# A change to a kernel

A Trainium2 kernel in raw Bass. Each change is traced through the code before it is run; then its result is given, and at the end why.

## The inputs

From the reference program:

~~~python
kernel_name = 'mk_adj_preln_d2_adj_512_702b9b'
_drawn_inputs = setup_inputs
def setup_inputs(seed: int = 0):
    np.random.seed(seed)
    _w = jnp.asarray
    def _rec_inputs():
        import jax
        import jax.numpy as jnp
        _gk = jax.random.key(seed)
        x = -0.0002928 + 1 * jax.random.normal(jax.random.fold_in(_gk, 1), (4096, 512), jnp.float32)
        _w = (1.0 + jnp.arange(4096, dtype=jnp.float32)) ** -0.5
        _w = _w / _w.mean()
        _pij = jnp.clip(0.00195312 * _w[:, None] * _w[None, :], 0.0, 1.0)
        _a = jax.random.uniform(jax.random.fold_in(_gk, 2), (4096, 4096)) < _pij
        _af = _a.astype(jnp.float32)
        adj = _af
        return x, adj
    x, adj = _rec_inputs()
    def _L0_gnn_setup():
        import jax, jax.numpy as jnp
        import numpy as np
        N = 8192
        D_IN = 512
        D_OUT = 512
        NEG_BIG = -9000000000000000.0
        key = jax.random.key(seed)
        kx, ka, kw, kb, kn, ke = jax.random.split(key, 6)
        x = jax.random.normal(kx, (N, D_IN), dtype=jnp.float32)
        adj = (jax.random.uniform(ka, (N, N)) > 0.9).astype(jnp.float32)
        stdv = 1.0 / np.sqrt(D_OUT)
        weight = jax.random.uniform(kw, (D_IN, D_OUT), minval=-stdv, maxval=stdv, dtype=jnp.float32)
        bias = jax.random.uniform(kb, (D_OUT,), minval=-stdv, maxval=stdv, dtype=jnp.float32)
        node_w = jax.random.uniform(kn, (D_IN, 1), minval=-1.0, maxval=1.0, dtype=jnp.float32)
        stdv_e = 1.0 / np.sqrt(D_IN)
        edge_w = jax.random.uniform(ke, (D_IN, D_IN), minval=-stdv_e, maxval=stdv_e, dtype=jnp.float32)
        return {'x': x, 'adj': adj, 'weight': weight, 'bias': bias, 'node_w': node_w, 'edge_w': edge_w}
    _L0_gnn_all = _L0_gnn_setup()
    _L0_gnn_in = {k: v for k, v in _L0_gnn_all.items() if k in ('weight', 'bias', 'node_w', 'edge_w', )}
    del _L0_gnn_all
    def _L1_gnn_setup():
        import jax, jax.numpy as jnp
        import numpy as np
        key = jax.random.key(seed)
        k1, k2, k3 = jax.random.split(key, 3)
        N, D_in, D_out = (8192, 512, 512)
        features = jax.random.normal(k1, (N, D_in), dtype=jnp.float32)
        adj = jax.random.uniform(k2, (N, N), dtype=jnp.float32)
        limit = float(np.sqrt(6.0 / (D_in + D_out)))
        weight = jax.random.uniform(k3, (D_in, D_out), dtype=jnp.float32, minval=-limit, maxval=limit)
        return {'features': features, 'adj': adj, 'weight': weight}
    _L1_gnn_all = _L1_gnn_setup()
    _L1_gnn_in = {k: v for k, v in _L1_gnn_all.items() if k in ('weight', )}
    del _L1_gnn_all
    return {
        "x": x,
        "adj": adj,
        "L0_gnn_weight": _L0_gnn_in["weight"],
        "L0_gnn_bias": _L0_gnn_in["bias"],
        "L0_gnn_node_w": _L0_gnn_in["node_w"],
        "L0_gnn_edge_w": _L0_gnn_in["edge_w"],
        "L1_gnn_weight": _L1_gnn_in["weight"],
    }
def setup_inputs(seed=0):
    import zlib
    import numpy as np
    out = dict(_drawn_inputs(seed))
    spreads = {}
    factors = {'L0_gnn_weight': 29.767, 'L0_gnn_node_w': 28.863, 'L0_gnn_edge_w': 35.327}
    for name, (base, spread) in spreads.items():
        noise = np.random.default_rng([zlib.crc32(name.encode()), seed]).standard_normal(out[name].shape)
        drawn = base * np.exp(spread * noise) if base else spread * noise
        out[name] = jnp.asarray(drawn.astype(out[name].dtype))
    for name, factor in factors.items():
        out[name] = (out[name] * factor).astype(out[name].dtype)
    return out
~~~

## The kernel

This version passes the check below. Parts that the changes do not touch are left out, as marked.

~~~python
from contextlib import ExitStack
import concourse.bass as bass
from concourse import mybir
import numpy as np
P = 128
N, D = 4096, 512
TILES = N // P
KD = D // P
CW = 512
CHUNKS = N // CW
BPC = CW // P
GT = 4
GROUPS = TILES // GT
EPS = 1e-5
NEG_BIG = -9000000000000000.0
H_SCALE = 64.0
W_SCALE = 64.0
G_SCALE = 8.0
S_SCALE = 16.0
# ... lines 20 to 25 stand in the diff
    engine.wait_ge(semaphore, value)
def build_program(nc, x, adj, weight, bias, node_w, edge_w, weight1, out):
    f32, f16 = mybir.dt.float32, mybir.dt.float16
# ... lines 29 to 34 stand in the diff
    adj_tiles = adj.rearrange("(t p) n -> t p n", p=P)
    out_tiles = out.rearrange("(t p) d -> t p d", p=P)
    with ExitStack() as ctx:
        def sb(name, shape, dt):
            return ctx.enter_context(nc.sbuf_tensor(name, shape, dt))
        def sem(name):
            return ctx.enter_context(nc.semaphore(name))
        gT_hi = sb("gT_hi", [P, KD, N], f16)
        gT_lo = sb("gT_lo", [P, KD, N], f16)
        s_hi = sb("s_hi", [P, TILES, D], f16)
        s_lo = sb("s_lo", [P, TILES, D], f16)
        probs = sb("probs", [P, N], f32)
        adj_sb = sb("adj_sb", [P, 2, N], f32)
        w1_hl = sb("w1_hl", [P, 2, KD, D], f16)
# ... lines 49 to 55 stand in the diff
        bias_sb = sb("bias_sb", [P, D], f32)
        ident = sb("ident", [P, P], f32)
# ... lines 58 to 61 left out
        logits = sb("logits", [P, TILES], f32)
        node_att = sb("node_att", [P, TILES], f32)
# ... lines 64 to 68 left out
        stats = sb("stats", [P, GT, 6], f32)
        moments = sb("moments", [P, GT, 2], f32)
# ... lines 71 to 73 left out
        rstd = sb("rstd", [P, GT], f32)
        chunk_max = sb("chunk_max", [P, CHUNKS], f32)
        row_max = sb("row_max", [P, 1], f32)
        neg_max = sb("neg_max", [P, 1], f32)
        chunk_sum = sb("chunk_sum", [P, 2, CHUNKS], f32)
        row_sum = sb("row_sum", [P, 1], f32)
        row_rec = sb("row_rec", [P, 1], f32)
        row_fac = sb("row_fac", [P, 1], f32)
        edge_hl = shared[:, 0:4096].rearrange("p (h k n) -> p h k n", h=2, k=KD)
        w_hl = shared[:, 4096:8192].rearrange("p (h k n) -> p h k n", h=2, k=KD)
        hT = probs[:, :].bitcast(f16).rearrange("p (s h k n) -> p s h k n", s=2, h=2, k=KD)
        xg = adj_sb[:, 0, :].rearrange("p (s t d) -> p s t d", s=2, t=GT)
        hg = adj_sb[:, 1, :].rearrange("p (s t d) -> p s t d", s=2, t=GT)
        stage_edge = s_lo[:, 24:32, :].rearrange("p a b -> p (a b)").bitcast(f32)
# ... lines 88 to 96 stand in the diff
                    s_hi[:, :, :].rearrange("p j d -> p (j d)").rearrange("p (t n) -> p t n", t=GT)]
        x1_grp = probs[:, :].rearrange("p (s t d) -> p s t d", s=2, t=GT)
        out_grp = s_lo[:, :, :].rearrange("p j d -> p (j d)").bitcast(f32).rearrange(
            "p (s t d) -> p s t d", s=4, t=GT)
        banks = ctx.enter_context(nc.psum_tensor("banks", [P, 8, 512], f32))
        hT_ps = [banks[:, b, :] for b in (0, 1)]
        g_ps = [banks[:, b, :] for b in (2, 3)]
        s_ps = [banks[:, b, :] for b in (4, 5)]
        node_ps = banks[:, 6, :]
        score_ps = [banks[:, b, :] for b in (0, 1)]
# ... lines 107 to 114 stand in the diff
        weight_in = sem("weight_in")
        w1_in = sem("w1_in")
# ... lines 117 to 121 left out
        stats_made = sem("stats_made")
# ... lines 123 to 140 left out
        adj_in = [[sem("adj_in00"), sem("adj_in01")], [sem("adj_in10"), sem("adj_in11")]]
        x_in = sem("x_in")
        xb_made = sem("xb_made")
        g_cur_made = sem("g_cur_made")
# ... lines 145 to 150 stand in the diff
        pT_done = sem("pT_done")
        pT_hi_made = sem("pT_hi_made")
        pT_lo_made = sem("pT_lo_made")
        att_done = sem("att_done")
        adjT_done = sem("adjT_done")
        adjT_made = sem("adjT_made")
# ... lines 157 to 159 left out
        x1_out = sem("x1_out")
        h1_made = sem("h1_made")
        h1T_done = sem("h1T_done")
        h1T_hi_made = sem("h1T_hi_made")
        h1T_lo_made = sem("h1T_lo_made")
        y_done = sem("y_done")
        y_hi_made = sem("y_hi_made")
        y_lo_made = sem("y_lo_made")
        y_stored = sem("y_stored")
# ... lines 169 to 172 left out
        z_done = sem("z_done")
        relu_made = sem("relu_made")
# ... lines 175 to 192 stand in the diff
            sp.dma_start(stage_edge.rearrange("p (k n) -> p k n", k=KD),
                         edge_w.rearrange("(k p) n -> p k n", p=P)).then_inc(edge_in, 16)
            sp.dma_start(xg[:, 1], x_groups[1]).then_inc(xg_in[1], 16)
            sp.dma_start(stage_w.rearrange("p (k n) -> p k n", k=KD),
                         weight.rearrange("(k p) n -> p k n", p=P)).then_inc(weight_in, 16)
            with nc.allow_non_contiguous_dma(reason="512 words, once"):
                sp.dma_start(node_f[:, :], node_w.rearrange("(k p) o -> p (k o)", p=P)).then_inc(node_in, 16)
            sp.dma_start(stage_w1.rearrange("p (k n) -> p k n", k=KD),
                         weight1.rearrange("(k p) n -> p k n", p=P)).then_inc(w1_in, 16)
            sp.dma_start(bias_sb[:, :], bias.rearrange("(o n) -> o n", o=1).to_broadcast((P, D))).then_inc(bias_in, 16)
            with sp.Fori(0, (GROUPS - 2) // 2) as s:
                for half_ in range(2):
                    g = s * 2 + half_
                    sp.wait_ge(h_made, g * GT + GT)
                    sp.dma_start(xg[:, half_], x_groups[bass.ds(g + 2, 1)].rearrange("o p t d -> (o p) t d")
                                 ).then_inc(xg_in[half_], 16)
            def load_adj(i, slot):
                for hf in range(2):
                    sp.dma_start(adj_sb[:, slot, hf * 2048:(hf + 1) * 2048],
                                 adj_tiles[bass.ds(i, 1), :, hf * 2048:(hf + 1) * 2048].rearrange("o p n -> (o p) n")
                                 ).then_inc(adj_in[slot][hf], 16)
            def load_x(i):
                sp.dma_start(x_sb[:, :], x_tiles[bass.ds(i, 1)].rearrange("o p d -> (o p) d")).then_inc(x_in, 16)
# ... lines 216 to 248 stand in the diff
                    sp.dma_start(to[:, a:b, :], y_dram[a:b, :, hl, :].rearrange("j p d -> p j d")).then_inc(y_in[n], 16)
            def load_adjT(G, slot):
# ... lines 251 to 257 stand in the diff
            sp.wait_ge(probs_made, TILES * CHUNKS)
            for sl in range(2):
                sp.wait_ge(adjT_out[sl], TILES * 2 * 16)
            load_adjT(0, 0)
            step(TILES)
            sp.wait_ge(y_stored, 31 * 16)
            load_y(2)
            sp.wait_ge(pT_done, TILES * CHUNKS)
            sp.wait_ge(x1_out, 31 * 16)
            load_x1(0, 0)
            load_x1(1, 1)
            sp.wait_ge(att_done, TILES * CHUNKS)
            load_adjT(1, 1)
            step(TILES + 1)
            sp.wait_ge(y_stored, TILES * 16)
            load_y(3)
            sp.wait_ge(x1_out, TILES * 16)
            def group(G, slot, ahead):
                if ahead:
                    sp.wait_ge(z_done, G * GT + GT)
                    load_adjT(G + 2, slot)
                for t in range(GT):
                    sp.wait_ge(out_made, G * GT + t + 1)
# ... lines 281 to 289 left out
            for sl in range(2):
                sp.wait_ge(out_stored[sl], GROUPS // 2 * GT * 16)
        @block.gpsimd
        def _(pool):
# ... lines 294 to 300 left out
            with pool.Fori(0, GROUPS) as g:
# ... lines 302 to 304 left out
            def copy_g(i):
                for hl, src in ((0, gT_hi), (1, gT_lo)):
                    nc.gpsimd.tensor_copy(g_cur[:, hl], src[:, :, bass.ds(i * P, P)]).then_inc(g_cur_made, 1)
# ... lines 308 to 331 stand in the diff
        def _(act):
            def hi_of_weight(to, src, arrived):
                act.wait_ge(arrived, 16)
                nc.scalar.activation(to, src, ACT.Copy, scale=W_SCALE).then_inc(w_hi_made, 1)
# ... lines 336 to 342 left out
            def project(g, slot, ahead):
                for m in range(KD):
# ... lines 345 to 347 left out
                    nc.scalar.activation(gT_hi[:, m, bass.ds(g * CW, CW)], g_ps[m % 2], ACT.Copy,
                                         scale=G_SCALE / (H_SCALE * W_SCALE)).then_inc(g_hi_made, 1)
                for t in range(GT):
                    act.wait_ge(s_done, g * GT + t + 1)
                    nc.scalar.activation(s_hi[:, bass.ds(g * GT + t, 1)].rearrange("p o d -> p (o d)"), s_ps[t % 2],
                                         ACT.Copy, scale=S_SCALE / (H_SCALE * W_SCALE)).then_inc(s_hi_made, 1)
# ... lines 354 to 356 left out
            project(0, 0, True)
            with act.Fori(0, (GROUPS - 2) // 2) as s:
# ... lines 359 to 370 stand in the diff
                        store_adjT(i, c // 2 - 1)
# ... lines 372 to 386 stand in the diff
                    if layer1 and c == 6:
                        act.wait_ge(y_done, i - 1)
                        wait_from(act, y_stored, (i - 2) * 16)
                        nc.scalar.activation(y_out[:, 0], y_ps, ACT.Copy,
                                             scale=Y_SCALE / (H_SCALE * W_SCALE)).then_inc(y_hi_made, 1)
                    if first and c == 4:
                        act.wait_ge(node_step, 3)
                        nc.scalar.activation(node_att[:, :], logits[:, :], ACT.Exp, bias=node_neg[:, :],
                                             accum_out=node_sum[:, :]).then_inc(node_exp_made, 1)
                if scores:
# ... lines 397 to 406 stand in the diff
                    nc.scalar.activation(out_grp[:, slot, t], banks[:, slot * GT + t, :], ACT.Relu,
                                         scale=1.0 / Y_SCALE).then_inc(relu_made, 1)
            group(0, 0)
            group(1, 1)
            with act.Fori(1, GROUPS // 2) as s:
# ... lines 412 to 415 left out
        def _(dve):
            def lo_of(to, src, scale, hi, made):
                nc.vector.scalar_tensor_tensor(out=to, in0=src, scalar=scale, in1=hi,
                                               op0=ALU.mult, op1=ALU.subtract).then_inc(made, 1)
            def newton_step(n, width):
                nc.vector.tensor_tensor(newton[:, 0:width], rough[:, 0:width], rough[:, 0:width], ALU.mult).then_inc(stats_made, 1)
                dve.wait_ge(stats_made, n + 1)
                nc.vector.tensor_tensor(newton[:, 0:width], newton[:, 0:width], var_eps[:, 0:width], ALU.mult).then_inc(stats_made, 1)
                dve.wait_ge(stats_made, n + 2)
                nc.vector.tensor_scalar(newton[:, 0:width], newton[:, 0:width], -0.5 * H_SCALE, 1.5 * H_SCALE,
                                        ALU.mult, ALU.add).then_inc(stats_made, 1)
                dve.wait_ge(stats_made, n + 3)
                nc.vector.tensor_tensor(rstd[:, 0:width], newton[:, 0:width], rough[:, 0:width], ALU.mult).then_inc(stats_made, 1)
                dve.wait_ge(stats_made, n + 4)
            GROUP_STATS = GT + 1 + 4
            def gather_stats(g, slot):
                for t in range(GT):
                    nc.vector.bn_stats(stats[:, t, :], xg[:, slot, t]).then_inc(stats_made, 1)
            def normalise(g, slot):
                base = g * GROUP_STATS
                for t in range(GT):
                    last = nc.vector.bn_aggr(moments[:, t, :], stats[:, t, :])
                last.then_inc(stats_made, 1)
                dve.wait_ge(stats_made, base + GT + 1)
                nc.vector.tensor_scalar(var_eps[:, :], moments[:, :, 1], EPS, None, ALU.add).then_inc(var_made, 1)
                dve.wait_ge(rough_made, g + 1)
                newton_step(base + GT + 1, GT)
                for t in range(GT):
                    nc.vector.tensor_scalar(hg[:, slot, t], xg[:, slot, t], moments[:, t, 0:1], rstd[:, t:t + 1],
                                            ALU.subtract, ALU.mult).then_inc(h_made, 1)
# ... lines 446 to 449 left out
            def project(g, slot, ahead, x_count):
# ... lines 451 to 460 left out
                for t in range(GT):
                    if t == 0 and x_count is not None:
                        dve.wait_ge(stats_made, (g + 2) * GROUP_STATS + GT)
# ... lines 464 to 470 left out
                nc.vector.tensor_scalar(logits[:, bass.ds(g * GT, GT)], node_ps[:, 0:GT], 1.0 / (H_SCALE * W_SCALE), None,
                                        ALU.mult).then_inc(logits_made, 1)
# ... lines 473 to 475 left out
            dve.wait_ge(stats_made, 0 * GROUP_STATS + GT)
# ... lines 477 to 488 left out
            dve.wait_ge(stats_made, 1 * GROUP_STATS + GT)
            normalise(1, 1)
            dve.wait_ge(w_hi_made, 4)
            lo_of(w1_hl[:, 1].rearrange("p k n -> p (k n)"), stage_w1, W_SCALE,
                  w1_hl[:, 0].rearrange("p k n -> p (k n)"), w_lo_made)
            project(0, 0, True, 32)
            with dve.Fori(0, (GROUPS - 4) // 2) as s:
# ... lines 496 to 499 left out
            project(GROUPS - 1, 1, False, None)
            dve.wait_ge(logits_made, GROUPS)
# ... lines 502 to 538 stand in the diff
                        nc.vector.tensor_scalar(var_eps[:, 0:1], moments[:, 0, 1:2], EPS, None, ALU.add).then_inc(var_made, 1)
# ... lines 540 to 546 stand in the diff
                        nc.vector.scalar_tensor_tensor(out=h1T[:, 1].rearrange("p k n -> p (k n)"), in0=h1T_ps, scalar=0.0,
                                                       in1=h1T[:, 0].rearrange("p k n -> p (k n)"),
                                                       op0=ALU.max, op1=ALU.subtract).then_inc(h1T_lo_made, 1)
                    if layer1 and c == 6:
                        dve.wait_ge(y_hi_made, i - 1)
                        lo_of(y_out[:, 1], y_ps, Y_SCALE / (H_SCALE * W_SCALE), y_out[:, 0], y_lo_made)
                    if first and c == 2:
                        dve.wait_ge(node_row_done, 1)
                        nc.vector.tensor_reduce(out=node_neg[:, :], in_=y_ps[:, 0:P], axis=AX.X, op=ALU.max,
                                                negate=True).then_inc(node_step, 1)
                    if first and c == 6:
                        dve.wait_ge(node_total_done, 1)
                        nc.vector.reciprocal(node_rec[:, :], y_ps[:, 0:1]).then_inc(node_step, 1)
                        dve.wait_ge(node_step, 4)
                        nc.vector.tensor_scalar(node_att[:, :], node_att[:, :], node_rec[:, :], 1.0 / (P_SCALE * S_SCALE),
                                                ALU.mult, ALU.mult).then_inc(node_step, 1)
                if scores:
                    dve.wait_ge(masked, i * CHUNKS + CHUNKS)
                    nc.vector.tensor_reduce(out=row_max[:, :], in_=chunk_max[:, :], axis=AX.X, op=ALU.max).then_inc(max_step, 1)
# ... lines 566 to 574 stand in the diff
                        dve.wait_ge(node_step, 5)
                    nc.vector.reduce_sum(out=row_sum[:, :], in_=chunk_sum[:, 1 - par, :], axis=AX.X).then_inc(sum_step, 1)
                    dve.wait_ge(sum_step, base + 1)
                    nc.vector.reciprocal(row_rec[:, :], row_sum[:, :]).then_inc(sum_step, 1)
                    dve.wait_ge(sum_step, base + 2)
# ... lines 580 to 590 stand in the diff
                    for t in range(GT):
# ... lines 592 to 595 left out
        def _(pe):
            def product(bank, stationary, moving, done):
                for k in range(KD):
                    for n, (a, b) in enumerate(((0, 0), (0, 1), (1, 0))):
                        last = nc.tensor.matmul(bank, stationary(a, k), moving(b, k), start=(k == 0 and n == 0),
                                                stop=(k == KD - 1 and n == 2))
                last.then_inc(done, 1)
            def transposed(bank, block_of, done):
                for b in range(BPC):
                    last = nc.tensor.transpose(bank[:, b * P:(b + 1) * P], block_of(b), ident[:, :])
                last.then_inc(done, 1)
# ... lines 607 to 610 left out
            def project(g, slot, ahead):
# ... lines 612 to 622 left out
                for t in range(GT):
                    wait_from(pe, s_lo_made, g * GT + t - 1)
                    rows = slice(t * P, (t + 1) * P)
                    product(s_ps[t % 2], lambda a, k: hT[:, slot, a, k, rows], lambda b, k: w_hl[:, b, k, :], s_done)
                    for k in range(KD):
                        for n, (a, b) in enumerate(((0, 0), (0, 1), (1, 0))):
                            last = nc.tensor.matmul(node_ps[:, t:t + 1], hT[:, slot, a, k, rows], node_hl[:, b, k:k + 1],
                                                    start=(k == 0 and n == 0), stop=(k == KD - 1 and n == 2))
                last.then_inc(node_done, 1)
# ... lines 632 to 636 left out
            with pe.Fori(0, (GROUPS - 2) // 2) as s:
# ... lines 638 to 643 stand in the diff
                if c == 0:
                    wait_from(pe, x1_made, i - 1)
# ... lines 646 to 656 stand in the diff
                        n = (i - 1) * CHUNKS + c
# ... lines 658 to 681 stand in the diff
                        nc.tensor.matmul(y_ps[:, 0:P], node_row[:, :], ident[:, :], start=True, stop=True).then_inc(node_row_done, 1)
# ... lines 683 to 695 stand in the diff
                        for n, (a, b) in enumerate(Y_LOADS):
                            if j == a:
                                pe.wait_ge(y_in[n], 32)
                    for t in range(GT):
                        for m, y in enumerate((y_hi, y_lo)):
                            last = nc.tensor.matmul(banks[:, slot * GT + t, :], adjT_grp[slot][:, t, j * P:(j + 1) * P],
                                                    y[:, j, :], start=(j == 0 and m == 0), stop=(j == TILES - 1 and m == 1))
                        if j == TILES - 1:
                            last.then_inc(z_done, 1)
# ... lines 705 to 727 left out
~~~

## The check

Each version is built for the chip and then run in the instruction-level simulator with its race detector on. The run must end, and the outputs must be finite and agree with the reference within bounds. A version can fail by a data race, a semaphore race, a deadlock, NaN or inf, wrong values, a read of memory that it has not written, or a refusal by the build. The simulator fills memory that was never written with NaN and refuses most reads of bytes that still belong to an earlier tile.

## Change 1, to the kernel above

~~~diff
--- before.py
+++ after.py
@@ -20,6 +20,28 @@
 P_SCALE = 256.0
 Y_SCALE = 64.0
 E_SCALE = G_SCALE * G_SCALE
+SUPER = CW // P
+SUPERS = TILES // SUPER
+class Row:
+    def __init__(self, R, s, par):
+        self.R, self.s, self.par = R, s, par
+        self.tile = s * 2 + (SUPER * R + par)
+        self.last = isinstance(s, int) and self.tile == TILES - 1
+        computed, moved = CHUNKS - R, CHUNKS - 1 - R
+        self.computed0 = s * (2 * computed) + (sum(SUPER * (CHUNKS - r) for r in range(R)) + par * computed)
+        self.moved0 = s * (2 * moved) + (sum(SUPER * (CHUNKS - 1 - r) for r in range(R)) + par * moved)
+        self.moved_half = s * moved + sum(SUPER // 2 * (CHUNKS - 1 - r) for r in range(R))
+        self.loaded_half = s * R + sum(SUPER // 2 * r for r in range(R))
+    def score_bank(self, c):
+        return (self.par * (CHUNKS - self.R) + c - self.R) % 2
+    def moved_slot(self, c):
+        return (self.par * (CHUNKS - 1 - self.R) + c - self.R - 1) % 2
+    def moved_uses(self, c):
+        return self.moved_half + (self.par * (CHUNKS - 1 - self.R) + c - self.R - 1) // 2
+    def loaded_slot(self, c):
+        return (self.par * self.R + c) % 2
+    def loaded_uses(self, c):
+        return self.loaded_half + (self.par * self.R + c) // 2
 def wait_from(engine, semaphore, value):
     if isinstance(value, int) and value <= 0:
         return
@@ -29,6 +51,7 @@
     ALU, ACT, AX = mybir.AluOpType, mybir.ActivationFunctionType, mybir.AxisListType
     adjT_dram = nc.dram_tensor("adjT_scratch", (TILES, P, N), f16, kind="Internal").ap()
     y_dram = nc.dram_tensor("y_scratch", (TILES, P, 2, D), f16, kind="Internal").ap()
+    scores_dram = nc.dram_tensor("scores_scratch", (TILES, P, N), f32, kind="Internal").ap()
     x1_dram = nc.dram_tensor("x1_scratch", (TILES, P, D), f32, kind="Internal").ap()
     x_groups = x.rearrange("(g t p) d -> g p t d", t=GT, p=P)
     x_tiles = x.rearrange("(t p) d -> t p d", p=P)
@@ -49,7 +72,8 @@
         shared = sb("shared", [P, 8192], f16)
         g_cur = sb("g_cur", [P, 2, KD, P], f16)
         x_sb = sb("x_sb", [P, D], f32)
-        x1_sb = sb("x1_sb", [P, D], f32)
+        scoresT_sb = sb("scoresT_sb", [P, 2, BPC, P], f32)
+        loaded = sb("loaded", [P, 2, CW], f32)
         h1_sb = sb("h1_sb", [P, D], f32)
         h1T = sb("h1T", [P, 2, KD, P], f16)
         y_out = sb("y_out", [P, 2, D], f16)
@@ -88,9 +112,10 @@
         stage_w = s_hi[:, 24:32, :].rearrange("p a b -> p (a b)").bitcast(f32)
         stage_w1 = s_hi[:, 16:24, :].rearrange("p a b -> p (a b)").bitcast(f32)
         penalty = shared[:, 0:2048].bitcast(f32).rearrange("p (s n) -> p s n", s=2)
-        pT_hi = shared[:, 2048:4096].rearrange("p (s b n) -> p s b n", s=4, b=BPC)
-        pT_lo = shared[:, 4096:6144].rearrange("p (s b n) -> p s b n", s=4, b=BPC)
-        adjT_sb = shared[:, 6144:8192].rearrange("p (s n) -> p s n", s=2)
+        pT_hi = shared[:, 2048:3072].rearrange("p (s b n) -> p s b n", s=2, b=BPC)
+        pT_lo = shared[:, 3072:4096].rearrange("p (s b n) -> p s b n", s=2, b=BPC)
+        adjT_sb = shared[:, 4096:6144].rearrange("p (s n) -> p s n", s=2)
+        raw = shared[:, 6144:8192].bitcast(f32).rearrange("p (s n) -> p s n", s=2)
         y_hi = gT_hi[:, :, :].rearrange("p k n -> p (k n)").rearrange("p (j d) -> p j d", d=D)
         y_lo = gT_lo[:, :, :].rearrange("p k n -> p (k n)").rearrange("p (j d) -> p j d", d=D)
         adjT_grp = [adj_sb[:, :, :].rearrange("p s n -> p (s n)").bitcast(f16).rearrange("p (t n) -> p t n", t=GT),
@@ -107,8 +132,8 @@
         pT_ps = [banks[:, b, :] for b in (2, 3)]
         adjT_ps = banks[:, 4, :]
         att_ps = banks[:, 5, :]
-        h1T_ps = banks[:, 6, :]
-        y_ps = banks[:, 7, :]
+        h1T_ps = y_ps = banks[:, 6, :]
+        scoresT_ps = banks[:, 7, :]
         ident_made = sem("ident_made")
         ones_made = sem("ones_made")
         edge_in = sem("edge_in")
@@ -145,6 +170,11 @@
         penalty_made = sem("penalty_made")
         score_done = sem("score_done")
         masked = sem("masked")
+        raw_made = sem("raw_made")
+        scoresT_done = sem("scoresT_done")
+        scoresT_made = sem("scoresT_made")
+        scoresT_out = [sem("scoresT_out0"), sem("scoresT_out1")]
+        loaded_in = [sem("loaded_in0"), sem("loaded_in1")]
         max_step = sem("max_step")
         exp_made = sem("exp_made")
         probs_made = sem("probs_made")
@@ -175,18 +205,26 @@
         out_made = sem("out_made")
         out_stored = [sem("out_stored0"), sem("out_stored1")]
         block = ctx.enter_context(nc.Block())
-        def steps(engine, body):
-            body(0)
-            body(1)
-            with engine.Fori(0, (TILES - 2) // 2) as s:
-                body(s * 2 + 2, parity=0)
-                body(s * 2 + 3, parity=1)
-            body(TILES)
-            body(TILES + 1)
-        def parts(i, parity):
+        def steps(engine, step, unroll_last=False):
+            for par in range(2):
+                step(par, Row(0, 0, par))
+            for par in range(2):
+                step(2 + par, Row(0, 1, par))
+            for R in range(1, SUPERS):
+                if unroll_last and R == SUPERS - 1:
+                    for s in range(SUPER // 2):
+                        for par in range(2):
+                            row = Row(R, s, par)
+                            step(row.tile, row)
+                else:
+                    with engine.Fori(0, SUPER // 2) as s:
+                        for par in range(2):
+                            row = Row(R, s, par)
+                            step(row.tile, row)
+        def parts(i, row):
             if isinstance(i, int):
-                return i < TILES, 1 <= i <= TILES, i >= 2, i % 2
-            return True, True, True, parity
+                return row is not None, 1 <= i <= TILES, i >= 2
+            return True, True, True
         @block.sync
         def _(sp):
             sp.dma_start(xg[:, 0], x_groups[0]).then_inc(xg_in[0], 16)
@@ -216,33 +254,53 @@
             sp.wait_ge(h_made, TILES)
             load_adj(0, 0)
             load_x(0)
-            def step(i, parity=0):
-                scores, products, layer1, par = parts(i, parity)
+            def load_scores(row, c):
+                i = row.tile
+                sp.wait_ge(masked, i * CHUNKS + (c - 1 if c >= 2 else 0))
+                sp.dma_start(loaded[:, row.loaded_slot(c), :],
+                             scores_dram[bass.ds(i, 1), :, c * CW:(c + 1) * CW].rearrange("o p n -> (o p) n")
+                             ).then_inc(loaded_in[row.loaded_slot(c)], 16)
+            def store_scoresT(row, c):
+                slot = row.moved_slot(c)
+                sp.wait_ge(scoresT_made, row.moved0 + c - row.R)
+                sp.dma_start(scores_dram[c * BPC:(c + 1) * BPC, :, bass.ds(row.tile * P, P)].rearrange("b p n -> p b n"),
+                             scoresT_sb[:, slot]).then_inc(scoresT_out[slot], 16)
+            def store_y(y):
+                sp.wait_ge(y_lo_made, y + 1)
+                sp.dma_start(y_dram[bass.ds(y, 1)].rearrange("o p h d -> (o p) h d"), y_out[:, :, :]).then_inc(y_stored, 16)
+            def step(i, row=None):
+                scores, products, layer1 = parts(i, row)
+                R = row.R if row else 0
+                if scores and R:
+                    for sl in range(2):
+                        sp.wait_ge(scoresT_out[sl], 16 * sum(SUPER // 2 * (CHUNKS - 1 - r) for r in range(R)))
+                    for c in range(min(R, 2)):
+                        load_scores(row, c)
                 if layer1:
                     sp.wait_ge(x1_made, i - 1)
-                    sp.dma_start(x1_dram[bass.ds(i - 2, 1)].rearrange("o p d -> (o p) d"), x1_sb[:, :]).then_inc(x1_out, 16)
-                    if products:
-                        load_x(i - 1)
+                    sp.dma_start(x1_dram[bass.ds(i - 2, 1)].rearrange("o p d -> (o p) d"), x_sb[:, :]).then_inc(x1_out, 16)
                 if scores:
                     if isinstance(i, int) and i == 0:
                         sp.wait_ge(hT_done, GROUPS * KD)
                         load_adj(1, 1)
-                    elif not (isinstance(i, int) and i == TILES - 1):
+                    elif not row.last:
                         sp.wait_ge(probs_made, i * CHUNKS)
                         sp.wait_ge(adjT_done, i * CHUNKS)
-                        load_adj(i + 1, 1 - par)
-                if layer1:
-                    store_y(i - 2)
-            def store_y(y):
-                sp.wait_ge(y_lo_made, y + 1)
-                sp.dma_start(y_dram[bass.ds(y, 1)].rearrange("o p h d -> (o p) h d"), y_out[:, :, :]).then_inc(y_stored, 16)
-            step(0)
-            step(1)
-            with sp.Fori(0, (TILES - 4) // 2) as s:
-                step(s * 2 + 2, parity=0)
-                step(s * 2 + 3, parity=1)
-            step(TILES - 2)
-            step(TILES - 1)
+                        load_adj(i + 1, 1 - row.par)
+                if layer1 and products:
+                    sp.wait_ge(x1_out, (i - 1) * 16)
+                    sp.wait_ge(h1_made, i - 1)
+                    load_x(i - 1)
+                for c in range(2, CHUNKS):
+                    if c == CHUNKS - 1 and layer1:
+                        store_y(i - 2)
+                    if scores and c < R:
+                        load_scores(row, c)
+                    if scores and c > R + 1:
+                        store_scoresT(row, c - 1)
+                if scores and R < CHUNKS - 1:
+                    store_scoresT(row, CHUNKS - 1)
+            steps(sp, step, unroll_last=True)
             def load_y(n):
                 a, b = Y_LOADS[n]
                 for hl, to in ((0, y_hi), (1, y_lo)):
@@ -251,7 +309,7 @@
                 sp.dma_start(adjT_grp[slot], adjT_dram[bass.ds(G * GT, GT)].rearrange("t p n -> p t n")).then_inc(adjT_in[slot], 16)
             def load_x1(G, slot):
                 sp.dma_start(x1_grp[:, slot], x1_dram[bass.ds(G * GT, GT)].rearrange("t p d -> p t d")).then_inc(x1_in[slot], 16)
-            sp.wait_ge(score_done, TILES * CHUNKS)
+            sp.wait_ge(score_done, SUPER * sum(CHUNKS - R for R in range(SUPERS)))
             sp.wait_ge(y_stored, 28 * 16)
             load_y(0)
             load_y(1)
@@ -308,24 +366,19 @@
             pool.wait_ge(g_lo_made, GROUPS * KD)
             pool.wait_ge(g_hi_made, GROUPS * KD)
             copy_g(0)
-            def step(i, parity=0):
-                scores, products, layer1, par = parts(i, parity)
+            def step(i, row=None):
+                scores, products, layer1 = parts(i, row)
+                par = row.par if row else 0
                 if layer1:
                     pool.wait_ge(var_made, i - 1 + GROUPS)
                     nc.gpsimd.tensor_tensor(rough[:, 0:1], var_eps[:, 0:1], half[:, 0:1], ALU.pow).then_inc(rough_made, 1)
                 if products:
                     pool.wait_ge(x_in, i * 16)
                     nc.gpsimd.tensor_tensor(x_sb[:, :], x_sb[:, :], bias_sb[:, :], ALU.add).then_inc(xb_made, 1)
-                if scores and not (isinstance(i, int) and i == TILES - 1):
-                    pool.wait_ge(score_done, i * CHUNKS + CHUNKS)
+                if scores and not row.last:
+                    pool.wait_ge(score_done, row.computed0 + CHUNKS - row.R)
                     copy_g(i + 1)
-            step(0)
-            step(1)
-            with pool.Fori(0, (TILES - 4) // 2) as s:
-                step(s * 2 + 2, parity=0)
-                step(s * 2 + 3, parity=1)
-            step(TILES - 2)
-            step(TILES - 1)
+            steps(pool, step, unroll_last=True)
             step(TILES)
             step(TILES + 1)
         @block.scalar
@@ -359,12 +412,19 @@
                 project(s * 2 + 1, 1, True)
                 project(s * 2 + 2, 0, True)
             project(GROUPS - 1, 1, False)
+            def copy_scoresT(row, c):
+                act.wait_ge(scoresT_done, row.moved0 + c - row.R)
+                slot = row.moved_slot(c)
+                wait_from(act, scoresT_out[slot], row.moved_uses(c) * 16)
+                nc.scalar.activation(scoresT_sb[:, slot].rearrange("p b n -> p (b n)"), scoresT_ps,
+                                     ACT.Copy).then_inc(scoresT_made, 1)
             def store_adjT(i, pair):
                 act.wait_ge(adjT_made, i * CHUNKS + 2 * pair + 2)
                 act.dma_start(adjT_dram[bass.ds(i, 1), :, pair * 1024:(pair + 1) * 1024].rearrange("o p n -> (o p) n"),
                               adjT_sb[:, pair % 2, :]).then_inc(adjT_out[pair % 2], 16)
-            def step(i, parity=0):
-                scores, products, layer1, par = parts(i, parity)
+            def step(i, row=None):
+                scores, products, layer1 = parts(i, row)
+                par = row.par if row else 0
                 first = isinstance(i, int) and i == 0
                 for c in range(CHUNKS):
                     if scores and c in (2, 4, 6):
@@ -372,15 +432,22 @@
                     if products:
                         n = (i - 1) * CHUNKS + c
                         act.wait_ge(pT_done, n + 1)
-                        wait_from(act, att_done, n - 3)
-                        nc.scalar.activation(pT_hi[:, c % 4].rearrange("p b n -> p (b n)"), pT_ps[c % 2], ACT.Copy,
+                        wait_from(act, att_done, n - 1)
+                        nc.scalar.activation(pT_hi[:, c % 2].rearrange("p b n -> p (b n)"), pT_ps[c % 2], ACT.Copy,
                                              scale=P_SCALE).then_inc(pT_hi_made, 1)
+                    if scores and c > row.R:
+                        act.wait_ge(score_done, row.computed0 + c - row.R + 1)
+                        wait_from(act, scoresT_done, row.moved0 + c - row.R - 2)
+                        nc.scalar.activation(raw[:, row.moved_slot(c), :], score_ps[row.score_bank(c)],
+                                             ACT.Copy).then_inc(raw_made, 1)
                     if scores:
                         act.wait_ge(adjT_done, i * CHUNKS + c + 1)
                         if c % 2 == 0:
                             wait_from(act, adjT_out[(c // 2) % 2], (i * 2 + c // 4) * 16)
                         nc.scalar.activation(adjT_sb[:, (c // 2) % 2, (c % 2) * CW:(c % 2 + 1) * CW], adjT_ps,
                                              ACT.Copy).then_inc(adjT_made, 1)
+                    if scores and c > row.R + 1:
+                        copy_scoresT(row, c - 1)
                     if layer1 and c == 3:
                         act.wait_ge(h1T_done, i - 1)
                         nc.scalar.activation(h1T[:, 0].rearrange("p k n -> p (k n)"), h1T_ps, ACT.Relu).then_inc(h1T_hi_made, 1)
@@ -397,10 +464,14 @@
                     store_adjT(i, CHUNKS // 2 - 1)
                     act.wait_ge(max_step, i * 2 + 2)
                     for c in range(CHUNKS):
-                        row = probs[:, c * CW:(c + 1) * CW]
-                        nc.scalar.activation(row, row, ACT.Exp, bias=neg_max[:, :], scale=1.0 / E_SCALE,
+                        piece = probs[:, c * CW:(c + 1) * CW]
+                        nc.scalar.activation(piece, piece, ACT.Exp, bias=neg_max[:, :], scale=1.0 / E_SCALE,
                                              accum_out=chunk_sum[:, par, c:c + 1]).then_inc(exp_made, 1)
+                    if row.R < CHUNKS - 1:
+                        copy_scoresT(row, CHUNKS - 1)
             steps(act, step)
+            step(TILES)
+            step(TILES + 1)
             def group(G, slot):
                 for t in range(GT):
                     act.wait_ge(z_done, G * GT + t + 1)
@@ -502,37 +573,49 @@
             nc.vector.tensor_reduce(out=node_col[:, :], in_=logits[:, :], axis=AX.X, op=ALU.max).then_inc(node_step, 1)
             dve.wait_ge(node_step, 1)
             nc.vector.tensor_scalar(node_row[:, :], ones[:, :], node_col[:, :], None, ALU.mult).then_inc(node_step, 1)
+            def make_penalty(i, c, par):
+                if c % 4 == 0:
+                    dve.wait_ge(adj_in[par][c // 4], (i - par) * 8 + 16)
+                wait_from(dve, masked, i * CHUNKS + c - 1)
+                nc.vector.tensor_scalar(penalty[:, c % 2], adj_sb[:, par, c * CW:(c + 1) * CW], 0.0,
+                                        NEG_BIG * E_SCALE, ALU.is_le, ALU.mult).then_inc(penalty_made, 1)
+            def wait_for_scores(i, row, c):
+                if c < row.R:
+                    dve.wait_ge(loaded_in[row.loaded_slot(c)], row.loaded_uses(c) * 16 + 16)
+                    dve.wait_ge(pT_done, (i - 1) * CHUNKS + c + 1)
+                else:
+                    dve.wait_ge(score_done, row.computed0 + c - row.R + 1)
+                dve.wait_ge(penalty_made, i * CHUNKS + c + 1)
             STATS0 = GROUPS * GROUP_STATS
             TILE_STATS = 2 + 4
-            def step(i, parity=0):
-                scores, products, layer1, par = parts(i, parity)
+            def step(i, row=None):
+                scores, products, layer1 = parts(i, row)
+                par = row.par if row else 0
                 first = isinstance(i, int) and i == 0
+                if scores:
+                    make_penalty(i, 0, par)
                 for c in range(CHUNKS):
-                    if scores:
-                        if layer1 and c == 1:
-                            dve.wait_ge(stats_made, STATS0 + (i - 2) * TILE_STATS + 1)
-                        if c % 4 == 0:
-                            dve.wait_ge(adj_in[par][c // 4], (i - par) * 8 + 16)
-                        nc.vector.tensor_scalar(penalty[:, c % 2], adj_sb[:, par, c * CW:(c + 1) * CW], 0.0,
-                                                NEG_BIG * E_SCALE, ALU.is_le, ALU.mult).then_inc(penalty_made, 1)
-                        if layer1 and c == 1:
-                            nc.vector.bn_aggr(moments[:, 0, :], stats[:, 0, :]).then_inc(stats_made, 1)
-                        dve.wait_ge(score_done, i * CHUNKS + c + 1)
-                        dve.wait_ge(penalty_made, i * CHUNKS + c + 1)
+                    if layer1 and c == 1:
+                        dve.wait_ge(stats_made, STATS0 + (i - 2) * TILE_STATS + 1)
+                    if scores and c == CHUNKS - 1:
+                        wait_for_scores(i, row, c)
                     if products:
                         dve.wait_ge(pT_hi_made, (i - 1) * CHUNKS + c + 1)
-                        lo_of(pT_lo[:, c % 4].rearrange("p b n -> p (b n)"), pT_ps[c % 2], P_SCALE,
-                              pT_hi[:, c % 4].rearrange("p b n -> p (b n)"), pT_lo_made)
+                        lo_of(pT_lo[:, c % 2].rearrange("p b n -> p (b n)"), pT_ps[c % 2], P_SCALE,
+                              pT_hi[:, c % 2].rearrange("p b n -> p (b n)"), pT_lo_made)
+                    if layer1 and c == 1:
+                        nc.vector.bn_aggr(moments[:, 0, :], stats[:, 0, :]).then_inc(stats_made, 1)
+                    if scores and c < CHUNKS - 1:
+                        wait_for_scores(i, row, c)
+                        make_penalty(i, c + 1, par)
                     if scores:
-                        nc.vector.tensor_tensor_reduce(probs[:, c * CW:(c + 1) * CW], score_ps[c % 2], penalty[:, c % 2],
+                        source = loaded[:, row.loaded_slot(c), :] if c < row.R else score_ps[row.score_bank(c)]
+                        nc.vector.tensor_tensor_reduce(probs[:, c * CW:(c + 1) * CW], source, penalty[:, c % 2],
                                                        1.0, -3.0e38, ALU.add, ALU.max,
                                                        chunk_max[:, c:c + 1]).then_inc(masked, 1)
                     if layer1 and c == 0:
                         dve.wait_ge(x1_made, i - 1)
-                        nc.vector.bn_stats(stats[:, 0, :], x1_sb[:, :]).then_inc(stats_made, 1)
-                    if layer1 and not scores and c == 1:
-                        dve.wait_ge(stats_made, STATS0 + (i - 2) * TILE_STATS + 1)
-                        nc.vector.bn_aggr(moments[:, 0, :], stats[:, 0, :]).then_inc(stats_made, 1)
+                        nc.vector.bn_stats(stats[:, 0, :], x_sb[:, :]).then_inc(stats_made, 1)
                     if layer1 and c == 1:
                         base = STATS0 + (i - 2) * TILE_STATS
                         dve.wait_ge(stats_made, base + 2)
@@ -540,7 +623,7 @@
                         dve.wait_ge(rough_made, i - 1 + GROUPS)
                         newton_step(base + 2, 1)
                         wait_from(dve, h1T_done, i - 2)
-                        nc.vector.tensor_scalar(h1_sb[:, :], x1_sb[:, :], moments[:, 0, 0:1], rstd[:, 0:1],
+                        nc.vector.tensor_scalar(h1_sb[:, :], x_sb[:, :], moments[:, 0, 0:1], rstd[:, 0:1],
                                                 ALU.subtract, ALU.mult).then_inc(h1_made, 1)
                     if layer1 and c == 3:
                         dve.wait_ge(h1T_hi_made, i - 1)
@@ -566,9 +649,9 @@
                     dve.wait_ge(max_step, i * 2 + 1)
                     nc.vector.tensor_scalar(neg_max[:, :], row_max[:, :], -1.0 / E_SCALE, None, ALU.mult).then_inc(max_step, 1)
                     for c in range(CHUNKS):
-                        row = probs[:, c * CW:(c + 1) * CW]
+                        piece = probs[:, c * CW:(c + 1) * CW]
                         dve.wait_ge(exp_made, i * CHUNKS + c + 1)
-                        nc.vector.tensor_tensor(row, row, adj_sb[:, par, c * CW:(c + 1) * CW], ALU.mult).then_inc(probs_made, 1)
+                        nc.vector.tensor_tensor(piece, piece, adj_sb[:, par, c * CW:(c + 1) * CW], ALU.mult).then_inc(probs_made, 1)
                 if products:
                     base = (i - 1) * 3
                     if isinstance(i, int) and i == 1:
@@ -580,11 +663,12 @@
                     nc.vector.tensor_tensor(row_fac[:, :], row_rec[:, :], node_att[:, bass.ds(i - 1, 1)], ALU.mult).then_inc(sum_step, 1)
                     dve.wait_ge(sum_step, base + 3)
                     dve.wait_ge(xb_made, i)
-                    wait_from(dve, x1_out, (i - 1) * 16)
                     dve.wait_ge(att_done, i * CHUNKS)
-                    nc.vector.scalar_tensor_tensor(out=x1_sb[:, :], in0=att_ps, scalar=row_fac[:, :], in1=x_sb[:, :],
+                    nc.vector.scalar_tensor_tensor(out=x_sb[:, :], in0=att_ps, scalar=row_fac[:, :], in1=x_sb[:, :],
                                                    op0=ALU.mult, op1=ALU.add).then_inc(x1_made, 1)
             steps(dve, step)
+            step(TILES)
+            step(TILES + 1)
             with dve.Fori(0, GROUPS // 2) as s:
                 for slot in range(2):
                     dve.wait_ge(x1_in[slot], s * 16 + 16)
@@ -638,6 +722,11 @@
                 project(s * 2 + 1, 1, True)
                 project(s * 2 + 2, 0, True)
             project(GROUPS - 1, 1, False)
+            def transpose_scores(row, c):
+                m = row.moved0 + c - row.R - 1
+                pe.wait_ge(raw_made, m + 1)
+                wait_from(pe, scoresT_made, m)
+                transposed(scoresT_ps, lambda b: raw[:, row.moved_slot(c), b * P:(b + 1) * P], scoresT_done)
             def add_products(i, c):
                 n = (i - 1) * CHUNKS + c
                 pe.wait_ge(pT_lo_made, n + 1)
@@ -646,11 +735,12 @@
                 for b in range(BPC):
                     j = c * BPC + b
                     for m, (pT, s) in enumerate(((pT_hi, s_hi), (pT_hi, s_lo), (pT_lo, s_hi))):
-                        last = nc.tensor.matmul(att_ps, pT[:, c % 4, b, :], s[:, j, :], start=(j == 0 and m == 0),
+                        last = nc.tensor.matmul(att_ps, pT[:, c % 2, b, :], s[:, j, :], start=(j == 0 and m == 0),
                                                 stop=(j == TILES - 1 and m == 2))
                 last.then_inc(att_done, 1)
-            def step(i, parity=0):
-                scores, products, layer1, par = parts(i, parity)
+            def step(i, row=None):
+                scores, products, layer1 = parts(i, row)
+                par = row.par if row else 0
                 first = isinstance(i, int) and i == 0
                 for c in range(CHUNKS):
                     if products:
@@ -658,24 +748,27 @@
                         pe.wait_ge(probs_made, n + 1)
                         wait_from(pe, pT_lo_made, n - 1)
                         transposed(pT_ps[c % 2], lambda b: probs[:, c * CW + b * P:c * CW + (b + 1) * P], pT_done)
+                    if scores and c >= row.R:
+                        k = c - row.R
+                        if k == 0:
+                            pe.wait_ge(g_cur_made, i * 2 + 2)
+                        wait_from(pe, masked, i * CHUNKS + (c - 1 if k >= 2 else 0))
+                        wait_from(pe, raw_made, row.moved0 + (k - 2 if k >= 2 else 0))
+                        product(score_ps[row.score_bank(c)], lambda a, k: g_cur[:, a, k, :],
+                                lambda b, k: (gT_hi, gT_lo)[b][:, k, c * CW:(c + 1) * CW], score_done)
+                        if k >= 2:
+                            transpose_scores(row, c - 1)
                     if scores:
-                        n = i * CHUNKS + c
-                        if c == 0:
-                            pe.wait_ge(g_cur_made, i * 2 + 2)
-                        wait_from(pe, masked, n - 1)
-                        product(score_ps[c % 2], lambda a, k: g_cur[:, a, k, :],
-                                lambda b, k: (gT_hi, gT_lo)[b][:, k, c * CW:(c + 1) * CW], score_done)
                         if c % 4 == 0:
                             pe.wait_ge(adj_in[par][c // 4], (i - par) * 8 + 16)
-                        wait_from(pe, adjT_made, n)
+                        wait_from(pe, adjT_made, i * CHUNKS + c)
                         transposed(adjT_ps, lambda b: adj_sb[:, par, c * CW + b * P:c * CW + (b + 1) * P], adjT_done)
                     if layer1 and c == 2:
                         pe.wait_ge(h1_made, i - 1)
-                        wait_from(pe, h1T_lo_made, i - 2)
+                        wait_from(pe, y_lo_made, i - 2)
                         transposed(h1T_ps, lambda k: h1_sb[:, k * P:(k + 1) * P], h1T_done)
                     if layer1 and c == 5:
                         pe.wait_ge(h1T_lo_made, i - 1)
-                        wait_from(pe, y_lo_made, i - 2)
                         product(y_ps, lambda a, k: h1T[:, a, k, :], lambda b, k: w1_hl[:, b, k, :], y_done)
                     if first and c == 0:
                         pe.wait_ge(node_step, 2)
@@ -683,13 +776,16 @@
                     if first and c == 5:
                         pe.wait_ge(node_exp_made, 1)
                         nc.tensor.matmul(y_ps[:, 0:1], ones[:, :], node_sum[:, :], start=True, stop=True).then_inc(node_total_done, 1)
-                    if products and c >= 2:
-                        add_products(i, c - 2)
+                    if products and c >= 1:
+                        add_products(i, c - 1)
+                if scores and row.R < CHUNKS - 1:
+                    transpose_scores(row, CHUNKS - 1)
                 if products:
-                    add_products(i, CHUNKS - 2)
                     add_products(i, CHUNKS - 1)
             pe.wait_ge(s_lo_made, TILES)
             steps(pe, step)
+            step(TILES)
+            step(TILES + 1)
             def group(G, slot, first=False):
                 for j in range(TILES):
                     if first:
~~~

### Trace

1. The diff in order.
 - Helpers: `SUPER`=4, `SUPERS`=8 and `Row`, which gives counts and slots.
 - DRAM: `scores_dram` added.
 - SBUF: `x1_sb` dropped; `scoresT_sb` and `loaded` added.
 - `shared`: `pT_hi`, `pT_lo` shrink to two slots, `adjT_sb` moves, `raw` is new.
 - PSUM: `h1T_ps` and `y_ps` share bank 6; `scoresT_ps` takes bank 7.
 - Seven semaphores added; `steps`, `parts` rewritten.
 - Sync queue: score stores and loads, `x_sb` gating, `store_y` moved to c=7.
 - Pool: `score_done` target.
 - Scalar: raw copies, `copy_scoresT`, `att_done` depth.
 - Vector: penalty one chunk ahead, source from `loaded` or PSUM, x1 in place.
 - PE: products only for c ≥ R, `transpose_scores`, products one chunk behind.

2. Row counts. Tile = 4R+2s+par, so R=0 gives 0..3 and R=7 gives 28..31. R=0 computes 8 chunks per tile and moves 7; R=3 computes 5 and moves 4; R=7 computes 1 and moves 0. Tile 13 (R=3, s=0, par=1): `computed0` = 4(8+7+6)+5 = 89, `moved0` = 4(7+6+5)+4 = 76. The total computed is 4·36 = 144, the number sync awaits. A pair of tiles always has an even number of computed, moved and loaded items, so the `% 2` slots alternate without a break. For R=7 `moved0` is `s * 0` plus a constant; its value is 112 whatever s is.

3. Space. `gT_hi`, `gT_lo`, `s_hi`, `s_lo` take 131072 bytes per partition; `probs` 16384, `adj_sb` 32768, `w1_hl` 8192, `shared` 16384: 204800. `g_cur`, `x_sb`, `h1_sb`, `h1T`, `y_out`, `bias_sb` add 12288; `scoresT_sb` and `loaded` 8192; `ident` 512: 225792. Printed small tensors add about 0.5 KiB. The left-out tensors include `ones` and `node_row`, whose uses suggest about 1 KiB together. That gives about 227.4 thousand bytes against 229376 active. The Trainium skill's 208 KiB after descriptor scratch was already exceeded by the passing version (about 214.5 KiB), so the build does not hold the kernel to it. The rest of the margin rests on left-out lines.

4. `shared` overlays. `raw` is f16 6144:8192, giving 2×512 f32. `raw`, `adjT_sb` lie over `w_hl`, whose last reader is PE in `project`; Scalar waits `score_done` or `adjT_done`, which PE signals later in its in-order stream. `pT` lies over `edge_hl` and is first written in step 1. The penalty keeps its bytes and follows `logits_made`. No overlap in time.

5. Score banks 0 and 1. May PE overwrite chunk c-2 early? It waits `masked` ≥ i*8+c-1, so chunk c-2 is masked, and `raw_made` ≥ moved0+k-2. For tile 0, c=3: raw of chunk 1 is the first move, and the wait is for 1. For k<2 it waits for all earlier rows. The write side closes for both readers.

6. Two readers of one score bank. Scalar waits `score_done`, then `activation(raw[...], score_ps[...])`. Vector waits `score_done` and `penalty_made`, then runs `tensor_tensor_reduce(..., score_ps[...])`. Vector does not wait on `raw_made`. Vector's `lo_of` waits `pT_hi_made`, which Scalar signals just before its raw copy, so the two reads can easily overlap. The Trainium skill's PSUM page counts ScalarE-read against VectorE-read on one bank and quadrant as a collision on the chip. No bytes are changed by either, so as a data race with a writer it is none; whether the check's bank-conflict rule includes two reads is not printed. This stays open as the main risk.

7. `raw` and bank 7. Move m = moved0+c-R-1. The raw copy waits `scoresT_done` ≥ m-1, so the slot's move m-2 has been transposed. `transpose_scores` waits `raw_made` ≥ m+1 and `scoresT_made` ≥ m, so bank 7 has been emptied. R=6 has only c=7, done after the loop; R=7 has none.

8. `scoresT_sb`. Scalar waits `scoresT_out[slot]` ≥ 16·`moved_uses`. Tile 1, c=1: q=7, slot 1, three earlier uses (q=1,3,5), and 7//2=3. Hence each slot has one DMA in flight per semaphore. The store writes `scores_dram[c*4+b, p, tile*128+n]`, the transpose of chunk c. Is a score its own transpose? Both operands are g, and the pairs (0,0),(0,1),(1,0) are symmetric, so yes to rounding.

9. Loads. Tile i in super R reads columns of supers c<R; each such tile moved chunk R>c, so every byte was written. Sync waits both `scoresT_out` for all supers below R: for R=1, 16·14 per slot, and four tiles of seven moves give 14 per slot. Reuse of `loaded` waits `masked` ≥ i*8+c-1, or i*8 for c<2. Tile 13, c=2: slot (3+2)%2=1, used before by c=0 of that row, already masked. `loaded_uses` = 6+5//2 = 8, so Vector waits for 144; slot 1 had 6 loads in supers 0–2, one in tile 12, one at c=0, and this is the ninth. Agrees.

10. `probs` under a loaded chunk. A computed chunk's `score_done` implied that PE had transposed the old `probs` chunk; a loaded one has no product. `dve.wait_ge(pT_done, (i - 1) * CHUNKS + c + 1)` supplies that order.

11. Penalty one ahead. `make_penalty(c+1)` waits `masked` ≥ i*8+c, so the slot's chunk c-1 is finished; chunk 0 of a row waits for chunk 6 of the row before. `penalty_made` is awaited in order.

12. `pT` with two slots. Scalar waits `att_done` ≥ n-1, so n-2 is consumed; Vector's `pT_lo` follows `pT_hi_made`. PE issues `add_products(i, c-1)` in iteration c, and Scalar's iteration c needs only c-2. No cycle. `att_ps` reuse still has `x1_made`.

13. Bank 6. The h1 transpose waits `y_lo_made` i-2, after both y readers; the y product waits `h1T_lo_made` i-1, after both h1T readers. In step 0, `node_row` follows `node_step` 2, past the `node_ps` reads; `node_total` follows `node_exp_made`, past the Vector maximum. Ordered.

14. `x_sb`. x1 for tile i-2 is stored to DRAM, normalised into `h1_sb`, and only then does `load_x(i-1)` go out, behind `x1_out` and `h1_made`. Pool adds the bias after `x_in`; Vector writes after `xb_made`. At step 32 `load_x(31)` runs; step 33 loads nothing. The removed `x1_out` wait is covered by that chain.

15. Deadlock. Sync in step i waits `h1_made` i-1, reached at Vector c=1, which of that step's score loads needs only loads 0 and 1, already issued, and also needs Pool's `rough`. Scalar's third copy in a row needs the first store, which sync issues after that point; Vector c=1 does not need it. `store_y` at c=7 waits Vector c=6; at that time stores through chunk 5 have gone, and the copy of chunk 7 needs no later one. Vector's early score wait at c=7 needs PE's product 7, which waits masked chunk 5 and raw chunk 5. At the row's end PE's last transpose waits for Scalar's copy of chunk 6 in iteration 7, before the exponentials. No circle found.

16. Tail. `step(TILES)` has `row=None`, par 0, so `chunk_sum[:, 1]` is tile 31's. Group banks 6 and 7 are written after `y_in`, hence after every y read.

17. Weighing. Counts, slots and orders close. The open point is step 6, which is possible only if two unordered reads count as a conflict; space is tight but seems to fit. The riskiest new access, `loaded` from `scores_dram`, is closed by the two `scoresT_out` waits. The forecast is a pass.

Verdict before the run: it passes the check (chance of passing: 66 in 100).

### Result

The version failed with a data race.

~~~text
PsumBankConflict: PSUM bank conflict (core 0): DVE READ(banks) and the earlier Activation READ(banks) both use PSUM bank 1, partitions 0-31, and nothing orders them: the earlier instruction is Activation instruction #102 and engine DVE is only synchronized with Activation instructions through #100.
Prior Instruction I-2303 : ACT Activation wait:S[score_done]>=2 out=[dt.float32@shared_set+3072:[[4096, 128], [1, 512]]] in=[dt.float32@banks_set+512:[[4096, 128], [1, 512]], 0, 1, 0] func=ActivationFunctionType.Copy  update:S[raw_made]++1
Current Instruction I-5746 : DVE TENSOR_TENSOR_REDUCE_ADD_MAX out=[dt.float32@probs_set+512:[[4096, 128], [1, 512]], dt.float32@chunk_max_set+1:[[8, 128], [1, 1]]] in=[dt.float32@banks_set+512:[[4096, 128], [1, 512]], dt.float32@shared_set+512:[[4096, 128], [1, 512]], -300000000000000000000000000000000000000, 1] isa_opcode=174 verify=True op_name=TENSOR_TENSOR_REDUCE_ADD_MAX rd1_en=True subdim=0 shape=CustomDveShape.TTSS imm2=0.0 row=1 perf_max=0 stateful=False 
~~~

## Trying a fix

Step 6 found this. Activation #102 is the raw copy of tile 0, chunk 1 (score_done 2), in bank 1; the Vector reduce of that chunk knows Activation only through #100. Making Vector await raw_made for every c > R orders all such pairs.

~~~diff
--- before.py
+++ after.py
@@ -586,4 +586,6 @@
                 else:
                     dve.wait_ge(score_done, row.computed0 + c - row.R + 1)
+                    if c > row.R:
+                        dve.wait_ge(raw_made, row.moved0 + c - row.R)
                 dve.wait_ge(penalty_made, i * CHUNKS + c + 1)
             STATS0 = GROUPS * GROUP_STATS
~~~

Chunk c is move c-R-1, so the new count includes its raw copy; a later copy in the same bank already follows masked through PE. The new risk is a circle: Vector at c=1 needs Scalar iteration 1, whose copies need no store behind h1_made. At c=7 the raw copy needs pT_done and att_done of chunk 5, both free of Vector's last lo_of. A second hidden fault remains possible, but a pass is likely. Chance of passing: 84 in 100.

The patched version passed the check.

The run confirms that with the added `raw_made` wait the check finds no fault; the patched version was not run on a chip. The patch cures the fault: the reduction now follows the raw copy of its chunk. It gives up the overlap of the two reads, and at c=7 also holds `lo_of` behind the copy, because `wait_for_scores` stands first there. No other printed place needs the wait.

## Why change 1 failed

The Trainium skill's PSUM page decides the case: different engines' accesses to one bank and quadrant must be ordered, reads against reads too. It reports ScalarE-read with VectorE-read raising `PSUM_COLLISION` on every execute measured with overlapping streams, colliding reads mostly returning wrong data, so results on a chip could be wrong. Before the change, the only printed reader of `score_ps` was Vector. This kernel on a chip: not run.

The trace in hindsight. Step 6 went wrong. It found the exact pair and noted "Vector does not wait on `raw_made`", then discounted it: "No bytes are changed by either, so as a data race with a writer it is none". It left open whether the check's bank-conflict rule includes two reads, although the PSUM page it cited counts two reads as a collision. Listing what Scalar and Vector each await for tile 0, chunk 1 shows only `score_done` in common, so the two reads can be seen to be unordered before the run.

What step 6 says of `pT_hi_made` holds for tiles with `products`; tile 0, where the failure came, has none, and there too nothing orders the two reads. Step 17 carried the error on, calling the finding open and ranking `loaded` as the riskiest new access. Step 5 is right but covers only PE's writes against the two readers.

The recounted numbers of steps 2, 8 and 9 hold. So do the sums of step 3, except that its 214.5 KiB for the passing version leaves out the roughly 1.5 KiB of small and left-out tensors that it counts for the new one; about 216 KiB matches, and its conclusion stands. The patched version passed, so the space question of step 3 did not stop the build.

To carry over. When a change lets a second engine access a PSUM bank, check that the two engines' accesses to the same quadrant, reads included, are ordered by a wait or a chain of waits: a shared wait on the producer alone leaves two reads unordered, and by the PSUM page they collide if they overlap in time.
